# A change to a kernel

A Trainium2 kernel in raw Bass. Each change is traced through the code before it is run; then its result is given, and at the end why.

## The kernel

This version passes the check below. Parts that the changes do not touch are left out, as marked.

~~~python
from contextlib import ExitStack
import concourse.bass as bass
from concourse import mybir
F32 = mybir.dt.float32
BF16 = mybir.dt.bfloat16
FP16 = mybir.dt.float16
U32 = mybir.dt.uint32
ALU = mybir.AluOpType
ACT = mybir.ActivationFunctionType
AX = mybir.AxisListType
P = 128
RING = 4
X_RING = 3
EPS = 1e-5
def preact_involution_kernel(nc, x, dw, a1, gam1, bet1, mu1, var1, pw, a2, gam2, bet2, mu2, var2, W, b, out):
    B, C, H, WD = x.shape
    KK = 9
    NPIX = H * WD
    TILES = B * C // P
    ROWS = 7
    CH = ROWS * WD
    CHUNKS = H // ROWS
    QUARTERS = CHUNKS // 2
    QP = 2 * CH
    QR = 2 * ROWS
    HP, WP = H + 2, WD + 2
    UNITS = QUARTERS * KK
    SLOTS = 3
    JOBS = CHUNKS // 2
    N_GROUP = 2 * NPIX
# ... lines 31 to 37 stand in the diff
        def sb(name, shape, dt):
            return ctx.enter_context(nc.sbuf_tensor(name, shape, dt))
        def sem(name):
            return ctx.enter_context(nc.semaphore(name))
        xb = sb("xb", [P, X_RING, NPIX], F32)
        signs = sb("signs", [P, 2, HP, WP], BF16)
# ... lines 44 to 50 stand in the diff
        ident = sb("ident", [P, P], FP16)
        ident_bf = sb("ident_bf", [P, P], BF16)
        pw_k = sb("pw_k", [P, P], BF16)
        dw_diag = sb("dw_diag", [P, KK, P], BF16)
        pw_block = sb("pw_block", [P, P], BF16)
        pw_a = sb("pw_a", [P, P], BF16)
        pw_b = sb("pw_b", [P, P], BF16)
        ident_sg = sb("ident_sg", [P, P], BF16)
        pw_a_sg = sb("pw_a_sg", [P, P], BF16)
        pw_b_sg = sb("pw_b_sg", [P, P], BF16)
        ident_f32 = sb("ident_f32", [P, P], F32)
        w_t = sb("w_t", [P, KK, C], F32)
        bias = sb("bias", [P, KK], F32)
        col = sb("col", [P, 30], F32)
        minus_half = sb("minus_half", [P, 2], F32)
        minus_k_terms = sb("minus_k_terms", [P, 1], BF16)
        dws = sb("dws", [P, KK], F32)
        RAW = KK * C + C + 2 * KK + 10
        raw = prod[:, 0, 0, 0:RAW]
        LARGE = KK * C + KK
        w_raw, b_raw = raw[:, 0:KK * C], raw[:, KK * C:LARGE]
# ... lines 72 to 78 stand in the diff
         SG, NTAU, A_SC, B_SC, A_BI, B_BI,
         HALF_T0, NEG_HALF_T0, KEEP_A, KEEP_B, STEP_A, STEP_B, W_A, W_B,
         TMP, VE1, VE2,
         SGD, NEG_D, S2_SG, NEG_K, NEG_DK, Z_BI) = range(30)
        SUM0, SH0, NM0, SQ0, SHV0, VAR0, RP0, R0, ZS, ZB, INVZ, RATIO, NEG_ZS, HALF_B = range(14)
        SUM1, SH1, NM1, SQ1, SHV1, VARIANCE1, RP1, QS, QB, B4, INV1, QS_ZS, MEAN1, CEN1 = range(14, 28)
        sums = sb("sums", [P, 2, JOBS], F32)
        scaled = sb("scaled", [P, JOBS], F32)
        def c_(n):
            return col[:, n:n + 1]
        def two(n):
# ... lines 90 to 100 stand in the diff
        sum0_done, nm0_done, sq0_done, var0_done, r0_done = sem("sum0_done"), sem("nm0_done"), sem("sq0_done"), sem("var0_done"), sem("r0_done")
        signs_done, inv_z_done, ratio_done = sem("signs_done"), sem("inv_z_done"), sem("ratio_done")
        sum1_done, nm1_done, sq1_done, var1_done, r1_done = sem("sum1_done"), sem("nm1_done"), sem("sq1_done"), sem("var1_done"), sem("r1_done")
        shuffled = [sem(f"shuffled_{name}") for name in ("mean0", "var0", "mean1", "var1")]
        pow0_done, pow1_done, r0_step, r1_step = sem("pow0_done"), sem("pow1_done"), sem("r0_step"), sem("r1_step")
        last_summed = sem("last_summed")
        q_done, inverse_done, b4_done = sem("q_done"), sem("inverse_done"), sem("b4_done")
        mirrored = [sem("mirrored0"), sem("mirrored1")]
        dw_ready, ab_done, pw_ready, relu_done, h_ready, x1_done = (
            sem("dw_ready"), sem("ab_done"), sem("pw_ready"), sem("relu_done"), sem("h_ready"), sem("x1_done"))
        taps_ready, prod_done = sem("taps_ready"), sem("prod_done")
        summed67, summed45, summed36, summed = sem("summed67"), sem("summed45"), sem("summed36"), sem("summed")
        folded, paired = [sem(f"folded{i}") for i in range(BUFS)], sem("paired")
        mean_added, summed67_first = sem("mean_added"), sem("summed67_first")
        stored = [sem("stored0"), sem("stored1")]
        def wait(eng, s, value):
            if value > 0:
                eng.wait_ge(s, value)
        class Tile:
            def __init__(self, n):
                self.n, self.slot, self.x_slot, self.par = n, n % RING, n % X_RING, n % 2
                self.first, self.last = n == 0, n == TILES - 1
            def count(self, per, plus=0):
# ... lines 124 to 165 stand in the diff
                else:
                    sp.wait_ge(summed, quarter(t, qq) + 1)
                sp.dma_start(out_t[t.n, :, qq * QP:(qq + 1) * QP],
                             ob[:, qq % 2, :]).then_inc(stored[qq % 2], 16)
            def mirror_half(t, half):
                wait(sp, q_done, t.count(2, half + 1))
                for side in range(2):
                    own, other = slice(side * C, side * C + C), slice(P - C - side * C, P - side * C)
# ... lines 174 to 193 stand in the diff
        def _(pool):
# ... lines 195 to 201 stand in the diff
                               pattern=[[-1, P]], channel_multiplier=1).then_inc(ident_ready, 1)
            pool.wait_ge(var_eps_ready, 1)
            pool.tensor_tensor(col[:, RS1:RS2 + 1], col[:, VE1:VE2 + 1], minus_half[:], ALU.pow).then_inc(rs_ready, 1)
            pool.wait_ge(consts_ready, 1)
            def s_(t, n):
                return st[:, t.slot, n:n + 1]
            def rstd(t, shuf, own, other, var, var_done, power, pow_done):
                wait(pool, shuf, t.count(1, 1))
                pool.tensor_scalar(s_(t, var), s_(t, own), s_(t, other), EPS * N_GROUP, ALU.add, ALU.add).then_inc(var_done, 1)
                wait(pool, var_done, t.count(1, 1))
                pool.tensor_tensor(s_(t, power), s_(t, var), minus_half[:, 0:1], ALU.pow).then_inc(pow_done, 1)
            def rstd0(t):
                rstd(t, shuffled[1], SQ0, SHV0, VAR0, var0_done, RP0, pow0_done)
            def rstd1(t):
                rstd(t, shuffled[3], SQ1, SHV1, VARIANCE1, var1_done, RP1, pow1_done)
# ... lines 217 to 242 left out
            def add36(t, qq):
# ... lines 244 to 246 left out
                pool.tensor_tensor(pr[3], pr[3], pr[6], ALU.add).then_inc(summed36, 1)
            def final(t, qq):
                g = quarter(t, qq)
                pr = planes(g)
                wait(pool, stored[qq % 2], t.count(16 * 2, 16 * (qq // 2)))
# ... lines 252 to 293 stand in the diff
                for out_side in range(2):
                    for side in range(2):
# ... lines 296 to 308 stand in the diff
                        own = slice(image * C, image * C + C)
# ... lines 310 to 404 stand in the diff
                acts(s_(t, ZB), s_(t, NM0), ACT.Identity, scale=s_(t, R0), bias=c_(Z_BI))
                acts(s_(t, NEG_ZS), s_(t, ZS), ACT.Copy, scale=-1.0 / N_GROUP).then_inc(r0_done, 1)
                act.wait_ge(r0_done, t.count(1, 1))
                acts(s_(t, HALF_B), s_(t, ZB), ACT.Copy, scale=-0.5 / JOBS)
            def q_pass(t):
                if t.first:
                    act.wait_ge(bias_ready, 1)
                act.wait_ge(pow1_done, t.count(1, 1))
                acts(s_(t, QS), s_(t, RP1), ACT.Copy, scale=float(N_GROUP) ** 0.5).then_inc(r1_step, 1)
                acts(s_(t, MEAN1), s_(t, NM1), ACT.Copy, scale=-1.0)
                act.wait_ge(r1_step, t.count(1, 1))
                acts(s_(t, QS_ZS), s_(t, QS), ACT.Copy, scale=s_(t, ZS))
                acts(s_(t, QB), s_(t, CEN1), ACT.Copy, scale=s_(t, QS)).then_inc(r1_done, 1)
                act.wait_ge(r1_done, t.count(1, 1))
                wait(act, prod_done, t.count(UNITS, -UNITS))
            def q_half(t, half):
                a, z = half * H // 2, (half + 1) * H // 2
                acts(q[:, t.par, 1 + a:1 + z, 1:1 + WD], rows3(xb[:, t.x_slot, :])[:, a:z, :], ACT.Identity,
                     scale=s_(t, QS_ZS), bias=s_(t, QB)).then_inc(q_done, 1)
            def centre_bias(t):
                act.wait_ge(inverse_done, t.count(1, 1))
                acts(s_(t, B4), s_(t, INV1), ACT.Identity, bias=bias[:, 4:5]).then_inc(b4_done, 1)
            def add_mean(t, qq):
                g = quarter(t, qq)
# ... lines 429 to 463 stand in the diff
            steps = [0]
            def then(ins):
                steps[0] += 1
                ins.then_inc(dve_set, 1)
                dve.wait_ge(dve_set, steps[0])
            def s_(t, n):
                return st[:, t.slot, n:n + 1]
            PAIR = [i ^ 1 for i in range(32)]
            def shuffle(t, ready, own, other, shuf):
                wait(dve, ready, t.count(1, 1))
                v.stream_shuffle(s_(t, other), s_(t, own), PAIR).then_inc(shuf, 1)
            def mean0(t):
                shuffle(t, sum0_done, SUM0, SH0, shuffled[0])
            def var0(t):
                shuffle(t, sq0_done, SQ0, SHV0, shuffled[1])
            def mean1(t):
# ... lines 480 to 488 stand in the diff
            then(v.tensor_scalar(c_(SGD), p_(A2), 1.0, -2.0, ALU.is_gt, ALU.mult))
            then(v.tensor_scalar(c_(SGD), c_(SGD), 1.0, None, ALU.add))
            v.tensor_scalar(ident_sg[:], ident[:], c_(SGD), None, ALU.mult).then_inc(signs_ready, 1)
            v.tensor_copy(ident_bf[:], ident[:]).then_inc(signs_ready, 1)
# ... lines 493 to 495 left out
            dve.wait_ge(rs_ready, 1)
            for g, be, mu, rs, s, t in ((GAM1, BET1, MU1, RS1, S1, T1), (GAM2, BET2, MU2, RS2, S2, T2)):
                then(v.tensor_tensor(c_(s), p_(g), c_(rs), ALU.mult))
# ... lines 499 to 505 stand in the diff
            then(v.tensor_scalar(c_(NTAU), c_(NTAU), 1.0, None, ALU.add))
            then(v.tensor_tensor(two(A_SC), two(S1), two(SG), ALU.mult))
            then(v.tensor_scalar(two(A_BI), two(SG), c_(T1), None, ALU.mult))
            then(v.tensor_scalar(c_(HALF_T0), c_(T1), 0.0, 0.5, ALU.is_equal, ALU.mult))
            v.tensor_scalar(c_(NEG_HALF_T0), c_(HALF_T0), -1.0, None, ALU.mult)
            v.tensor_scalar(two(KEEP_A), two(A_BI), 0.0, None, ALU.is_le)
            v.tensor_scalar(c_(TMP), c_(HALF_T0), -1.0, 1.0, ALU.mult, ALU.add)
            then(v.tensor_scalar(two(STEP_A), two(A_SC), 0.0, c_(HALF_T0), ALU.not_equal, ALU.mult))
# ... lines 514 to 520 stand in the diff
            then(v.tensor_tensor(c_(NEG_K), c_(NEG_K), c_(STEP_A), ALU.add))
            then(v.tensor_tensor(minus_k_terms[:], c_(NEG_K), c_(STEP_B), ALU.add))
            then(v.tensor_scalar(c_(NEG_D), p_(A2), -1.0, None, ALU.add))
# ... lines 524 to 549 stand in the diff
            def ratio(t):
                dve.wait_ge(inv_z_done, t.count(1, 1))
                v.tensor_scalar(s_(t, RATIO), s_(t, INVZ), c_(S2_SG), None, ALU.mult).then_inc(ratio_done, 1)
            def x1_sum(t, j):
                if j == 0:
# ... lines 555 to 561 stand in the diff
                v.reciprocal(s_(t, INV1), s_(t, QS)).then_inc(inverse_done, 1)
            def product(t, u):
                qq, k = divmod(u, KK)
                dy, dx = divmod(k, 3)
                if u == 0:
                    dve.wait_ge(q_done, t.count(2, 2))
                if u == 4:
                    dve.wait_ge(b4_done, t.count(1, 1))
                g = quarter(t, qq)
                if k == 0:
                    wait(dve, folded[g % BUFS], 16 * (g // BUFS))
                if k == 3:
# ... lines 574 to 580 stand in the diff
                    psum.rearrange("p j (a b) -> p j a b", b=WD),
                    s_(t, B4) if k == 4 else bias[:, k:k + 1],
                    q[:, t.par, r:r + QR, dx:dx + WD].rearrange("p (j a) b -> p j a b", j=2),
                    ALU.add, ALU.mult).then_inc(prod_done, 1)
            def pair(t, qq):
                g = quarter(t, qq)
                if on_pool(g):
# ... lines 588 to 594 stand in the diff
                pr = prod[:, g % BUFS, :, :]
                dve.wait_ge(prod_done, KK * (g + 1))
                v.tensor_tensor(pr[:, 0:3, :], pr[:, 0:3, :], pr[:, 3:6, :], ALU.add).then_inc(last_summed, 1)
                dve.wait_ge(last_summed, 1)
                dve.wait_ge(mean_added, g // 2 + 1)
                v.tensor_tensor(pr[:, 0:3, :], pr[:, 0:3, :], pr[:, 6:9, :], ALU.add).then_inc(last_summed, 1)
                dve.wait_ge(last_summed, 2)
                v.tensor_tensor(pr[:, 0, :], pr[:, 0, :], pr[:, 1, :], ALU.add).then_inc(last_summed, 1)
# ... lines 603 to 649 stand in the diff
MEAN_DELAY = 11
ADD45_DELAY = 18
ADD36_DELAY = 20
OUT_DELAY = 22
# ... lines 654 to 672 left out
~~~

## The check

Each version is built for the chip and then run in the instruction-level simulator with its race detector on. The run must end, and the outputs must be finite and agree with the reference within bounds. A version can fail by a data race, a semaphore race, a deadlock, NaN or inf, wrong values, a read of memory that it has not written, or a refusal by the build. The simulator fills memory that was never written with NaN and refuses most reads of bytes that still belong to an earlier tile.

## Change 1, to the kernel above

~~~diff
--- before.py
+++ after.py
@@ -31,7 +31,7 @@
     BUFS = 3
     PLANES = 9
     PAIR_K = KK - 1
-    assert P == 2 * C and UNITS % SLOTS == 0 and CH <= 512
+    assert P == 2 * C and CH <= 512
     x_t = x.rearrange("(n s) c h w -> n (s c) (h w)", s=2)
     out_t = out.rearrange("(n s) c h w -> n (s c) (h w)", s=2)
     with ExitStack() as ctx:
@@ -44,7 +44,7 @@
         q = sb("q", [P, 2, HP, WP], F32)
         mirror = sb("mirror", [P, 2, QUARTERS, ROWS, WP], F32)
         unused = sb("unused", [P, NPIX], BF16)
-        ab = sb("ab", [P, 2, 2, CH], BF16)
+        ab = sb("ab", [P, 2, 2, 2, CH], BF16)
         prod = sb("prod", [P, BUFS, PLANES, QP], F32)
         ob = sb("ob", [P, 2, QP], F32)
         st = sb("st", [P, RING, 28], F32)
@@ -72,7 +72,7 @@
         pw_raw, dw_raw = raw[:, LARGE:LARGE + C], raw[:, LARGE + C:LARGE + C + KK]
         prm = raw[:, RAW - 10:RAW]
         tap_ps = ctx.enter_context(nc.psum_tensor("tap_ps", [P, SLOTS, 2, 512], F32))
-        conv_ps = ctx.enter_context(nc.psum_tensor("conv_ps", [P, 2, 512], F32))
+        dw_ps = ctx.enter_context(nc.psum_tensor("dw_ps", [P, 2, 512], F32))
         A1, GAM1, BET1, MU1, VAR1, A2, GAM2, BET2, MU2, VAR2 = range(10)
         (RS1, RS2,
          S1, SA, T1, S2, T2,
@@ -90,11 +90,10 @@
             return col[:, n:n + 2]
         def p_(n):
             return prm[:, n:n + 1]
-        params_in, bn2_in, weights_in = sem("params_in"), sem("bn2_in"), sem("weights_in")
-        w_in, w_both_in = sem("w_in"), sem("w_both_in")
+        signed_in, bn1_in, bn2_in, w_in = sem("signed_in"), sem("bn1_in"), sem("bn2_in"), sem("w_in")
         ident_ready, pads_ready, half_ready = sem("ident_ready"), sem("pads_ready"), sem("half_ready")
         pool_set, dve_set, act_set = sem("pool_set"), sem("dve_set"), sem("act_set")
-        var_eps_ready, rs_ready, signs_ready = sem("var_eps_ready"), sem("rs_ready"), sem("signs_ready")
+        var_eps_ready, rs_ready, signs_ready, signs_set = sem("var_eps_ready"), sem("rs_ready"), sem("signs_ready"), sem("signs_set")
         bias_ready, w_turned, pw_turned, k_ready, pwk_ready = sem("bias_ready"), sem("w_turned"), sem("pw_turned"), sem("k_ready"), sem("pwk_ready")
         consts_ready, w_copied = sem("consts_ready"), sem("w_copied")
         x_loaded = [sem(f"x_loaded{i}") for i in range(X_RING)]
@@ -124,42 +123,60 @@
                 return self.n * per + plus
             def rounds(self, per=16):
                 return (self.n // X_RING + 1) * per
-        def program(step):
-            for i in range(-3, TILES + 1):
-                step(*(Tile(i + d) if 0 <= i + d < TILES else None for d in range(-1, 4)))
+        def tiles(place, g, delay=0):
+            for n in range(TILES):
+                if UNITS * n + EARLY.get(n, {}).get(place, COURSE[place]) + delay == g:
+                    yield Tile(n)
+        def jobs(g, delay):
+            for j in range(JOBS):
+                for t in tiles(f"job{j}", g, delay):
+                    yield t, j
+        def quarters(g, delay):
+            qq, rest = divmod(g - delay, KK)
+            if not rest and 0 <= qq < TILES * QUARTERS:
+                yield Tile(qq // QUARTERS), qq % QUARTERS
+        def taps(g):
+            if 0 <= g < TILES * UNITS:
+                yield Tile(g // UNITS), g % UNITS
+        units = range(-2 * UNITS - 4, TILES * UNITS + 2 * UNITS)
         def quarter(t, qq):
             return t.n * QUARTERS + qq
         def on_pool(g):
             return g % 2 == 1
         def planes(g):
             return [prod[:, g % BUFS, n, :] for n in range(PLANES)]
-        def due(u, delay, first, every, count, now, later):
-            for piece in range(count):
-                at = first + every * piece + delay
-                tile = now if at < UNITS else later
-                if tile and at % UNITS == u:
-                    yield tile, piece
-        def jobs_due(u, delay, mid, front):
-            return due(u, delay, FIRST_JOB, JOB_EVERY, JOBS, front, mid)
-        def quarters_due(u, delay, done, taps):
-            return due(u, delay, 0, KK, QUARTERS, taps, done)
+        def slots_in_turn():
+            freed, holder, found = {}, [None] * SLOTS, {}
+            for g in units:
+                for t, j in jobs(g, X1_DELAY):
+                    freed["job", t.count(JOBS, j)] = len(freed)
+                for t, u in taps(g):
+                    if u % KK != PAIR_K or on_pool(g // KK):
+                        freed["tap", g] = len(freed)
+                for t, qq in quarters(g, KK):
+                    if not on_pool(quarter(t, qq)):
+                        freed["tap", KK * quarter(t, qq) + PAIR_K] = len(freed)
+            for g in units:
+                uses = [("tap", g) for _ in taps(g)] + [("job", t.count(JOBS, j)) for t, j in jobs(g, PW_DELAY)]
+                for use in uses:
+                    slot = min(range(SLOTS), key=lambda s: freed.get(holder[s], -1))
+                    found[use] = slot, holder[slot]
+                    holder[slot] = use
+            return found
+        slots = slots_in_turn()
         def rows3(ap):
             return ap.rearrange("p (a b) -> p a b", b=WD)
         block = ctx.enter_context(nc.Block())
         @block.sync
         def _(sp):
-            for n, v in enumerate((a1, gam1, bet1, mu1, var1)):
-                sp.dma_start(prm[0:C, n:n + 1], v.rearrange("(c a) -> c a", a=1)).then_inc(params_in, 16)
-            sp.dma_start(pw_raw[0:C, :], pw).then_inc(params_in, 16)
-            sp.dma_start(dw_raw[0:C, :], dw.rearrange("c a i j -> c (a i j)")).then_inc(params_in, 16)
+            sp.dma_start(dw_raw, dw.rearrange("c a i j -> c (a i j)").unsqueeze(0).broadcast_to([2, C, KK])).then_inc(signed_in, 16)
+            sp.dma_start(pw_raw, pw.unsqueeze(0).broadcast_to([2, C, C])).then_inc(signed_in, 16)
             sp.dma_start(xb[:, 0, :], x_t[0]).then_inc(x_loaded[0], 16)
-            sp.dma_start(w_raw[0:C, :].rearrange("c (k i) -> c k i", k=KK), W.rearrange("(c k) i -> c k i", k=KK)).then_inc(w_in, 16)
-            sp.dma_start(b_raw[0:C, :], b.rearrange("(c k) -> c k", k=KK)).then_inc(w_in, 16)
-            sp.wait_ge(params_in, 16 * 7)
-            sp.wait_ge(bn2_in, 16 * 5)
-            sp.dma_start(raw[C:P, LARGE:RAW], raw[0:C, LARGE:RAW]).then_inc(weights_in, 16)
-            sp.wait_ge(w_in, 16 * 2)
-            sp.dma_start(raw[C:P, 0:LARGE], raw[0:C, 0:LARGE]).then_inc(w_both_in, 16)
+            sp.dma_start(w_raw.rearrange("p (k i) -> p k i", k=KK),
+                         W.rearrange("(c k) i -> c k i", k=KK).unsqueeze(0).broadcast_to([2, C, KK, C])).then_inc(w_in, 16)
+            sp.dma_start(b_raw, b.rearrange("(c k) -> c k", k=KK).unsqueeze(0).broadcast_to([2, C, KK])).then_inc(w_in, 16)
+            for n in range(1, X_RING):
+                sp.dma_start(xb[:, n, :], x_t[n]).then_inc(x_loaded[n], 16)
             def store(t, qq):
                 if t.last and qq == QUARTERS - 1:
                     sp.wait_ge(last_summed, 4)
@@ -174,20 +191,20 @@
                     for qq in range(half * 2, half * 2 + 2):
                         first = (2 * qq + side) * ROWS + 1
                         sp.dma_start(mirror[own, t.par, qq, :, :], q[other, t.par, first:first + ROWS, :]).then_inc(mirrored[half], 16)
-            def step(done, taps, mid, front, load):
-                if load and not load.first:
-                    wait(sp, q_done, load.count(2, -4))
-                    sp.dma_start(xb[:, load.x_slot, :],
-                                 x_t[load.n]).then_inc(x_loaded[load.x_slot], 16)
-                for u in range(UNITS):
-                    for t, qq in quarters_due(u, OUT_DELAY + 1, done, taps):
-                        store(t, qq)
-                    for half in range(2):
-                        if mid and u == Q_AT[half] + 1:
-                            if half == 0:
-                                wait(sp, taps_ready, mid.count(UNITS, -UNITS))
-                            mirror_half(mid, half)
-            program(step)
+            def load(t):
+                sp.wait_ge(q_done, t.count(2, 2 - 2 * X_RING))
+                sp.dma_start(xb[:, t.x_slot, :], x_t[t.n]).then_inc(x_loaded[t.x_slot], 16)
+            for g in units:
+                for t, qq in quarters(g, OUT_DELAY + 1):
+                    store(t, qq)
+                for half in range(2):
+                    for t in tiles(f"q{half}", g, 1):
+                        if half == 0:
+                            wait(sp, taps_ready, t.count(UNITS, -UNITS))
+                        mirror_half(t, half)
+                for t in tiles("load", g):
+                    if t.n >= X_RING:
+                        load(t)
             for s in stored:
                 sp.wait_ge(s, 16 * 2 * TILES)
         @block.gpsimd
@@ -195,7 +212,7 @@
             pool.memset(minus_half[:], -0.5).then_inc(pool_set, 1)
             pool.memset(ident[:], 0.0).then_inc(pool_set, 1)
             for n, v in enumerate((a2, gam2, bet2, mu2, var2)):
-                pool.dma_start(prm[0:C, 5 + n:6 + n], v.rearrange("(c a) -> c a", a=1)).then_inc(bn2_in, 16)
+                pool.dma_start(prm[:, 5 + n:6 + n], v.rearrange("(o c a) -> o c a", o=1, a=1).broadcast_to([2, C, 1])).then_inc(bn2_in, 16)
             pool.memset(pw_block[:], 0.0).then_inc(half_ready, 1)
             pool.wait_ge(pool_set, 2)
             pool.affine_select(out=ident[:], in_=ident[:], compare_op=ALU.not_equal, fill=1.0, base=0,
@@ -252,42 +269,49 @@
                 pool.wait_ge(summed45, g + 1)
                 pool.wait_ge(summed36, g + 1)
                 pool.tensor_tensor(ob[:, qq % 2, :], pr[3], pr[4], ALU.add).then_inc(summed, 1)
-            def step(done, taps, mid, front, load):
-                for u in range(UNITS):
-                    for what, delay in ((fold, FOLD_DELAY), (add67, ADD67_DELAY), (add68, ADD68_DELAY), (add45, ADD45_DELAY), (add36, ADD36_DELAY),
-                                        (final, OUT_DELAY)):
-                        for t, qq in quarters_due(u, delay, done, taps):
-                            if not (t.last and qq == QUARTERS - 1):
-                                what(t, qq)
-                    if front and u == R0_AT:
-                        rstd0(front)
-                    if mid and u == R1_AT:
-                        rstd1(mid)
-            program(step)
+            for g in units:
+                for what, delay in ((fold, FOLD_DELAY), (add67, ADD67_DELAY), (add68, ADD68_DELAY), (add45, ADD45_DELAY),
+                                    (add36, ADD36_DELAY), (final, OUT_DELAY)):
+                    for t, qq in quarters(g, delay):
+                        if not (t.last and qq == QUARTERS - 1):
+                            what(t, qq)
+                for t in tiles("rstd0", g):
+                    rstd0(t)
+                for t in tiles("rstd1", g):
+                    rstd1(t)
         @block.tensor
         def _(pe):
             pe.wait_ge(ident_ready, 1)
             pe.wait_ge(signs_ready, 3)
-            pe.matmul(conv_ps[:, 0, 0:P], pw_block[:], ident_bf[:], start=True, stop=True)
-            pe.matmul(conv_ps[:, 0, P:2 * P], pw_block[:], ident_sg[:], start=True, stop=True).then_inc(pw_turned, 1)
-            pe.wait_ge(pwk_ready, 1)
-            pe.matmul(conv_ps[:, 1, 0:1], pw_k[:], minus_k_terms[:], start=True, stop=True).then_inc(k_ready, 1)
-            pe.wait_ge(consts_ready, 1)
+            pe.matmul(tap_ps[:, 2, 0, 0:P], pw_block[:], ident_bf[:], start=True, stop=True)
+            pe.matmul(tap_ps[:, 2, 0, P:2 * P], pw_block[:], ident_sg[:], start=True, stop=True).then_inc(pw_turned, 1)
+            def turn_k():
+                pe.wait_ge(pwk_ready, 1)
+                pe.matmul(tap_ps[:, 2, 1, 0:1], pw_k[:], minus_k_terms[:], start=True, stop=True).then_inc(k_ready, 1)
             def turn_w():
                 pe.wait_ge(bias_ready, 1)
                 for k in range(KK):
                     for side in range(2):
                         own = slice(side * C, side * C + C)
-                        last = pe.matmul(tap_ps[own, 0, k // 8, (k % 8) * C:(k % 8) * C + C], w_raw[own, k * C:k * C + C],
+                        last = pe.matmul(tap_ps[own, 1, k // 8, (k % 8) * C:(k % 8) * C + C], w_raw[own, k * C:k * C + C],
                                          ident_f32[own, own], start=True, stop=True)
                 last.then_inc(w_turned, 1)
+            def wait_slot(kind, number):
+                before = slots[kind, number][1]
+                if before is None:
+                    return
+                was, n = before
+                if was == "job":
+                    pe.wait_ge(x1_done, n + 1)
+                elif n % KK == PAIR_K and not on_pool(n // KK):
+                    pe.wait_ge(paired, n // KK // 2 + 1)
+                else:
+                    pe.wait_ge(prod_done, n + 1)
             def unit(t, u):
                 qq, k = divmod(u, KK)
-                before = t.count(UNITS, u - SLOTS)
-                if before % KK == PAIR_K and not on_pool(before // KK):
-                    wait(pe, paired, before // KK // 2 + 1)
-                else:
-                    wait(pe, prod_done, before + 1)
+                g = t.count(UNITS, u)
+                slot = slots["tap", g][0]
+                wait_slot("tap", g)
                 for half in range(2):
                     if u == half * UNITS // 2:
                         pe.wait_ge(mirrored[half], t.count(64, 64))
@@ -296,13 +320,13 @@
                         own, to = slice(side * C, side * C + C), slice(out_side * C, out_side * C + C)
                         first = (2 * qq + side) * ROWS + 1
                         moving = q[own, t.par, first:first + ROWS, 1:1 + WD] if side == out_side else mirror[own, t.par, qq, :, 1:1 + WD]
-                        mm = pe.matmul(rows3(tap_ps[to, u % SLOTS, side, 0:CH]), w_t[own, k, :], moving, start=True, stop=True)
+                        mm = pe.matmul(rows3(tap_ps[to, slot, side, 0:CH]), w_t[own, k, :], moving, start=True, stop=True)
                 mm.then_inc(taps_ready, 1)
             def depthwise(t, j, taps):
                 if j == 0 and taps.start == 0:
                     pe.wait_ge(signs_done, t.count(1, 1))
                 if taps.start == 0:
-                    wait(pe, x1_done, t.count(JOBS, j))
+                    wait(pe, ab_done, t.count(JOBS, j))
                 for k in taps:
                     dy, dx = divmod(k, 3)
                     for image in range(2):
@@ -310,95 +334,112 @@
                         for chunk in range(2):
                             to = slice(chunk * C, chunk * C + C)
                             first = (2 * j + chunk) * ROWS + dy
-                            mm = pe.matmul(rows3(conv_ps[to, image, 0:CH]), dw_diag[own, k, own],
+                            mm = pe.matmul(rows3(dw_ps[to, image, 0:CH]), dw_diag[own, k, own],
                                            signs[own, t.par, first:first + ROWS, dx:dx + WD],
                                            start=(k == 0), stop=(k == KK - 1))
                 if taps.stop == KK:
                     mm.then_inc(dw_ready, 1)
             def pointwise(t, j):
+                slot = slots["job", t.count(JOBS, j)][0]
+                if t.first and j == 0:
+                    pe.wait_ge(consts_ready, 1)
+                    pe.wait_ge(w_copied, 1)
+                wait_slot("job", t.count(JOBS, j))
                 pe.wait_ge(ab_done, t.count(JOBS, j + 1))
                 for n, pw_n in enumerate((pw_a, pw_b)):
                     for chunk in range(2):
                         own = slice(chunk * C, chunk * C + C)
                         for image in range(2):
                             to = slice(image * C, image * C + C)
-                            mm = pe.matmul(conv_ps[to, chunk, 0:CH], pw_n[own, own], ab[own, n, image, :],
+                            mm = pe.matmul(tap_ps[to, slot, chunk, 0:CH], pw_n[own, own], ab[own, j % 2, n, image, :],
                                            start=(n == 0), stop=(n == 1))
                 mm.then_inc(pw_ready, 1)
             def add_h(t, j):
+                slot = slots["job", t.count(JOBS, j)][0]
                 pe.wait_ge(relu_done, t.count(JOBS, j + 1))
                 for n, pw_n in enumerate((pw_a_sg, pw_b_sg)):
                     for chunk in range(2):
                         own = slice(chunk * C, chunk * C + C)
                         for image in range(2):
                             to = slice(image * C, image * C + C)
-                            mm = pe.matmul(conv_ps[to, chunk, 0:CH], pw_n[own, own], ab[own, n, image, :],
+                            mm = pe.matmul(tap_ps[to, slot, chunk, 0:CH], pw_n[own, own], ab[own, j % 2, n, image, :],
                                            start=False, stop=(n == 1), skip_group_check=True)
                 mm.then_inc(h_ready, 1)
-            def step(done, taps, mid, front, load):
-                for u in range(UNITS):
-                    if mid and mid.first and u == TURN_AT:
-                        turn_w()
-                    if taps and taps.first and u == 0:
-                        pe.wait_ge(w_copied, 1)
-                    if taps:
-                        unit(taps, u)
-                    for part in range(3):
-                        for t, j in jobs_due(u, part, mid, front):
-                            depthwise(t, j, range(3 * part, 3 * part + 3))
-                    for t, j in jobs_due(u, PW_DELAY, mid, front):
-                        pointwise(t, j)
-                    for t, j in jobs_due(u, ADD_H_DELAY, mid, front):
-                        add_h(t, j)
-            program(step)
+            for g in units:
+                for t, u in taps(g):
+                    unit(t, u)
+                for part in range(3):
+                    for t, j in jobs(g, part):
+                        depthwise(t, j, range(3 * part, 3 * part + 3))
+                        if t.first and j == 0 and part == 2:
+                            turn_k()
+                            turn_w()
+                for t, j in jobs(g, PW_DELAY):
+                    pointwise(t, j)
+                for t, j in jobs(g, ADD_H_DELAY):
+                    add_h(t, j)
         @block.scalar
         def _(act):
             def acts(o, i, f, **kw):
                 return nc.scalar.activation(o, i, f, **kw)
-            act.wait_ge(weights_in, 16)
+            for n, v in enumerate((a1, gam1, bet1, mu1, var1)):
+                nc.scalar.dma_start(prm[:, n:n + 1], v.rearrange("(o c a) -> o c a", o=1, a=1).broadcast_to([2, C, 1])).then_inc(bn1_in, 16)
+            act.wait_ge(signed_in, 16 * 2)
             act.wait_ge(half_ready, 1)
             acts(dws[:], dw_raw, ACT.Sign).then_inc(act_set, 1)
             acts(pw_block[0:C, 0:C], pw_raw[0:C, :], ACT.Sign)
             acts(pw_block[C:P, C:P], pw_raw[C:P, :], ACT.Sign).then_inc(signs_ready, 1)
             def s_(t, n):
                 return st[:, t.slot, n:n + 1]
+            junk = [None]
+            def junk_free(done, value):
+                if junk[0]:
+                    act.wait_ge(*junk[0])
+                junk[0] = done, value
             def conv_act(t, j):
                 act.wait_ge(dw_ready, t.count(JOBS, j + 1))
-                acts(ab[:, 0, :, :], conv_ps[:, :, 0:CH], ACT.Sign, scale=c_(A_SC), bias=c_(A_BI))
-                acts(ab[:, 1, :, :], conv_ps[:, :, 0:CH], ACT.Sign, scale=c_(B_SC), bias=c_(B_BI)).then_inc(ab_done, 1)
+                wait(act, h_ready, t.count(JOBS, j - 1))
+                if t.first and j == 0:
+                    act.wait_ge(signs_set, 1)
+                acts(ab[:, j % 2, 0, :, :], dw_ps[:, :, 0:CH], ACT.Sign, scale=c_(A_SC), bias=c_(A_BI))
+                acts(ab[:, j % 2, 1, :, :], dw_ps[:, :, 0:CH], ACT.Sign, scale=c_(B_SC), bias=c_(B_BI)).then_inc(ab_done, 1)
             def relu_act(t, j):
+                slot = slots["job", t.count(JOBS, j)][0]
                 act.wait_ge(pw_ready, t.count(JOBS, j + 1))
-                acts(conv_ps[:, :, 0:CH], conv_ps[:, :, 0:CH], ACT.Relu, scale=c_(NEG_D), bias=c_(NEG_DK)).then_inc(relu_done, 1)
+                bank = tap_ps[:, slot, :, 0:CH]
+                acts(bank, bank, ACT.Relu, scale=c_(NEG_D), bias=c_(NEG_DK)).then_inc(relu_done, 1)
             def sum0(t):
                 act.wait_ge(x_loaded[t.x_slot], t.rounds())
-                wait(act, sq1_done, t.count(1, -1))
+                junk_free(sum0_done, t.count(1, 1))
                 acts(unused[:], xb[:, t.x_slot, :], ACT.Copy, scale=-1.0 / N_GROUP, accum_out=s_(t, SUM0)).then_inc(sum0_done, 1)
             def square0(t):
-                act.wait_ge(shuffled[0], t.count(1, 1))
-                acts(s_(t, NM0), s_(t, SUM0), ACT.Identity, bias=s_(t, SH0)).then_inc(nm0_done, 1)
-                act.wait_ge(nm0_done, t.count(1, 1))
+                junk_free(sq0_done, t.count(1, 1))
                 acts(unused[:], xb[:, t.x_slot, :], ACT.Square, bias=s_(t, NM0), accum_out=s_(t, SQ0)).then_inc(sq0_done, 1)
             def sum1(t):
                 act.wait_ge(x1_done, t.count(JOBS, JOBS))
                 wait(act, sum1_done, t.count(1, 0))
                 acts(scaled[:], sums[:, t.par, :], ACT.Identity, scale=s_(t, NEG_ZS), bias=s_(t, HALF_B),
                      accum_out=s_(t, SUM1)).then_inc(sum1_done, 1)
-            def square1(t, front):
+            def square1(t):
                 act.wait_ge(shuffled[2], t.count(1, 1))
                 acts(s_(t, NM1), s_(t, SUM1), ACT.Identity, bias=s_(t, SH1)).then_inc(nm1_done, 1)
                 act.wait_ge(nm1_done, t.count(2, 1))
                 acts(s_(t, CEN1), s_(t, ZB), ACT.Identity, bias=s_(t, NM1)).then_inc(nm1_done, 1)
                 act.wait_ge(nm1_done, t.count(2, 2))
-                if front:
-                    act.wait_ge(sq0_done, front.count(1, 1))
-                else:
-                    wait(act, sq1_done, t.count(1, 0))
+                junk_free(sq1_done, t.count(1, 1))
                 acts(unused[:], xb[:, t.x_slot, :], ACT.Square, scale=s_(t, ZS), bias=s_(t, CEN1), accum_out=s_(t, SQ1)).then_inc(sq1_done, 1)
             def sign0(t):
+                act.wait_ge(shuffled[0], t.count(1, 1))
+                acts(s_(t, NM0), s_(t, SUM0), ACT.Identity, bias=s_(t, SH0)).then_inc(nm0_done, 1)
+                act.wait_ge(nm0_done, t.count(1, 1))
                 wait(act, dw_ready, t.count(JOBS, -JOBS))
+                if t.first:
+                    act.wait_ge(pads_ready, 8)
                 acts(signs[:, t.par, 1:1 + H, 1:1 + WD], rows3(xb[:, t.x_slot, :]), ACT.Sign, bias=s_(t, NM0)).then_inc(signs_done, 1)
             def scales0(t):
                 act.wait_ge(pow0_done, t.count(1, 1))
+                if t.first:
+                    act.wait_ge(consts_ready, 1)
                 acts(s_(t, R0), s_(t, RP0), ACT.Copy, scale=float(N_GROUP) ** 0.5)
                 acts(s_(t, ZS), s_(t, RP0), ACT.Copy, scale=float(N_GROUP) ** 0.5, bias=1.0).then_inc(r0_step, 1)
                 act.wait_ge(r0_step, t.count(1, 1))
@@ -429,35 +470,22 @@
                 if on_pool(g):
                     act.wait_ge(prod_done, KK * (g + 1))
                     acts(prod[:, g % BUFS, 8, :], prod[:, g % BUFS, 8, :], ACT.Identity, bias=s_(t, MEAN1)).then_inc(mean_added, 1)
-            sum0(Tile(0))
-            square0(Tile(0))
-            act.wait_ge(pads_ready, 2)
-            sign0(Tile(0))
-            act.wait_ge(consts_ready, 1)
-            def step(done, taps, mid, front, load):
-                for u in range(UNITS):
-                    for t, qq in quarters_due(u, MEAN_DELAY, done, taps):
-                        add_mean(t, qq)
-                    for t, j in jobs_due(u, AB_DELAY, mid, front):
-                        conv_act(t, j)
-                    for t, j in jobs_due(u, RELU_DELAY, mid, front):
-                        relu_act(t, j)
-                    if front:
-                        for at, what in ((SUM0_AT, sum0), (SQUARE0_AT, square0), (SIGN0_AT, sign0), (SCALES0_AT, scales0)):
-                            if u == at and not (front.first and what is not scales0):
-                                what(front)
-                    if mid and u == SUM1_AT:
-                        sum1(mid)
-                    if mid and u == B4_AT + 1:
-                        centre_bias(mid)
-                    if mid and u == SQUARE1_AT:
-                        square1(mid, front)
-                    if mid and u == Q_AT[0]:
-                        q_pass(mid)
-                    for half in range(2):
-                        if mid and u == Q_AT[half]:
-                            q_half(mid, half)
-            program(step)
+            for g in units:
+                for t, qq in quarters(g, MEAN_DELAY):
+                    add_mean(t, qq)
+                for t, j in jobs(g, AB_DELAY):
+                    conv_act(t, j)
+                for t, j in jobs(g, RELU_DELAY):
+                    relu_act(t, j)
+                for place, what in (("sum0", sum0), ("sign0", sign0), ("square0", square0), ("scales0", scales0),
+                                    ("sum1", sum1), ("square1", square1), ("q0", q_pass)):
+                    for t in tiles(place, g):
+                        what(t)
+                for half in range(2):
+                    for t in tiles(f"q{half}", g):
+                        q_half(t, half)
+                for t in tiles("inverse", g, 1):
+                    centre_bias(t)
         @block.vector
         def _(dve):
             v = nc.vector
@@ -480,9 +508,12 @@
                 shuffle(t, sum1_done, SUM1, SH1, shuffled[2])
             def var1(t):
                 shuffle(t, sq1_done, SQ1, SHV1, shuffled[3])
-            v.memset(signs[:], 0.0).then_inc(pads_ready, 1)
-            v.memset(q[:], 0.0).then_inc(pads_ready, 1)
-            dve.wait_ge(weights_in, 16)
+            for edge in (signs, q):
+                for line in (0, HP - 1):
+                    v.memset(edge[:, :, line, :], 0.0).then_inc(pads_ready, 1)
+                    v.memset(edge[:, :, 1:HP - 1, line], 0.0).then_inc(pads_ready, 1)
+            dve.wait_ge(bn1_in, 16 * 5)
+            dve.wait_ge(bn2_in, 16 * 5)
             v.tensor_scalar(c_(VE1), p_(VAR1), EPS, None, ALU.add)
             v.tensor_scalar(c_(VE2), p_(VAR2), EPS, None, ALU.add).then_inc(var_eps_ready, 1)
             dve.wait_ge(ident_ready, 1)
@@ -499,7 +530,6 @@
                 then(v.tensor_tensor(c_(TMP), c_(s), p_(mu), ALU.mult))
                 then(v.tensor_tensor(c_(t), p_(be), c_(TMP), ALU.subtract))
             then(v.tensor_tensor(c_(SA), c_(S1), p_(A1), ALU.mult))
-            mean0(Tile(0))
             then(v.tensor_scalar(c_(SG), c_(S1), 0.0, 2.0, ALU.is_ge, ALU.mult))
             then(v.tensor_scalar(c_(SG), c_(SG), -1.0, None, ALU.add))
             then(v.tensor_scalar(c_(NTAU), c_(SA), 0.0, -2.0, ALU.is_ge, ALU.mult))
@@ -514,7 +544,7 @@
             v.tensor_scalar(two(W_A), two(SG), c_(TMP), None, ALU.mult)
             v.scalar_tensor_tensor(c_(A_BI), c_(A_SC), c_(NEG_HALF_T0), c_(A_BI), ALU.mult, ALU.add)
             then(v.scalar_tensor_tensor(c_(B_BI), c_(B_SC), c_(HALF_T0), c_(B_BI), ALU.mult, ALU.add))
-            v.tensor_tensor(two(A_SC), two(A_SC), two(KEEP_A), ALU.mult)
+            v.tensor_tensor(two(A_SC), two(A_SC), two(KEEP_A), ALU.mult).then_inc(signs_set, 1)
             v.tensor_tensor(two(STEP_A), two(STEP_A), two(SG), ALU.mult)
             then(v.tensor_scalar(c_(NEG_K), c_(T1), 0.0, None, ALU.is_gt))
             then(v.scalar_tensor_tensor(c_(NEG_K), c_(T1), 0.0, c_(NEG_K), ALU.is_lt, ALU.subtract))
@@ -524,26 +554,25 @@
             then(v.tensor_tensor(c_(NEG_D), c_(NEG_D), c_(SGD), ALU.mult))
             v.tensor_tensor(c_(S2_SG), c_(S2), c_(SGD), ALU.mult)
             dve.wait_ge(pw_turned, 1)
-            v.tensor_copy(pw_k[:], conv_ps[:, 0, 0:P]).then_inc(pwk_ready, 1)
-            v.tensor_scalar(pw_a[:], conv_ps[:, 0, 0:P], c_(W_A), None, ALU.mult)
-            v.tensor_scalar(pw_b[:], conv_ps[:, 0, 0:P], c_(W_B), None, ALU.mult)
-            v.tensor_scalar(pw_a_sg[:], conv_ps[:, 0, P:2 * P], c_(W_A), None, ALU.mult)
-            v.tensor_scalar(pw_b_sg[:], conv_ps[:, 0, P:2 * P], c_(W_B), None, ALU.mult)
+            v.tensor_copy(pw_k[:], tap_ps[:, 2, 0, 0:P]).then_inc(pwk_ready, 1)
+            v.tensor_scalar(pw_a[:], tap_ps[:, 2, 0, 0:P], c_(W_A), None, ALU.mult)
+            v.tensor_scalar(pw_b[:], tap_ps[:, 2, 0, 0:P], c_(W_B), None, ALU.mult)
+            v.tensor_scalar(pw_a_sg[:], tap_ps[:, 2, 0, P:2 * P], c_(W_A), None, ALU.mult)
+            v.tensor_scalar(pw_b_sg[:], tap_ps[:, 2, 0, P:2 * P], c_(W_B), None, ALU.mult)
             dve.wait_ge(k_ready, 1)
-            then(v.tensor_copy(c_(NEG_K), conv_ps[:, 1, 0:1]))
+            then(v.tensor_copy(c_(NEG_K), tap_ps[:, 2, 1, 0:1]))
             v.tensor_tensor(c_(NEG_DK), c_(NEG_D), c_(NEG_K), ALU.mult)
             then(v.tensor_tensor(c_(TMP), c_(NEG_K), c_(S2), ALU.mult))
             v.tensor_tensor(c_(Z_BI), c_(T2), c_(TMP), ALU.add).then_inc(consts_ready, 1)
             dve.wait_ge(consts_ready, 1)
-            dve.wait_ge(pads_ready, 2)
-            var0(Tile(0))
-            dve.wait_ge(w_both_in, 16)
+            dve.wait_ge(pads_ready, 8)
+            dve.wait_ge(w_in, 16 * 2)
             v.tensor_copy(ident_f32[:], ident[:])
             v.tensor_copy(bias[:], b_raw).then_inc(bias_ready, 1)
             def copy_w():
                 dve.wait_ge(w_turned, 1)
-                v.tensor_copy(w_t[:, 0:8, :].rearrange("p k c -> p (k c)"), tap_ps[:, 0, 0, :])
-                v.tensor_copy(w_t[:, 8, :], tap_ps[:, 0, 1, 0:C]).then_inc(w_copied, 1)
+                v.tensor_copy(w_t[:, 0:8, :].rearrange("p k c -> p (k c)"), tap_ps[:, 1, 0, :])
+                v.tensor_copy(w_t[:, 8, :], tap_ps[:, 1, 1, 0:C]).then_inc(w_copied, 1)
             def inv_z(t):
                 dve.wait_ge(r0_step, t.count(1, 1))
                 v.reciprocal(s_(t, INVZ), s_(t, ZS)).then_inc(inv_z_done, 1)
@@ -555,7 +584,8 @@
                     dve.wait_ge(ratio_done, t.count(1, 1))
                 dve.wait_ge(h_ready, t.count(JOBS, j + 1))
                 xj = xb[:, t.x_slot, j * QP:(j + 1) * QP].rearrange("p (a n) -> p a n", a=2)
-                v.scalar_tensor_tensor(xj, conv_ps[:, :, 0:CH], s_(t, RATIO), xj, ALU.mult, ALU.add,
+                slot = slots["job", t.count(JOBS, j)][0]
+                v.scalar_tensor_tensor(xj, tap_ps[:, slot, :, 0:CH], s_(t, RATIO), xj, ALU.mult, ALU.add,
                                        accum_out=sums[:, t.par, j:j + 1]).then_inc(x1_done, 1)
             def centre_bias(t):
                 wait(dve, r1_step, t.count(1, 1))
@@ -574,7 +604,7 @@
                     wait(dve, summed, g - BUFS + 1)
                 dve.wait_ge(taps_ready, t.count(UNITS, u + 1))
                 r = qq * QR + dy
-                psum = tap_ps[:, u % SLOTS, :, 0:CH]
+                psum = tap_ps[:, slots["tap", t.count(UNITS, u)][0], :, 0:CH]
                 place = psum if k == PAIR_K and not on_pool(g) else prod[:, g % BUFS, k, :].rearrange("p (j n) -> p j n", j=2)
                 v.scalar_tensor_tensor(
                     place.rearrange("p j (a b) -> p j a b", b=WD),
@@ -588,7 +618,7 @@
                     return
                 dve.wait_ge(prod_done, KK * (g + 1))
                 into = prod[:, g % BUFS, 7, :].rearrange("p (j n) -> p j n", j=2)
-                v.scalar_tensor_tensor(into, tap_ps[:, (KK * g + PAIR_K) % SLOTS, :, 0:CH], s_(t, MEAN1), into,
+                v.scalar_tensor_tensor(into, tap_ps[:, slots["tap", KK * g + PAIR_K][0], :, 0:CH], s_(t, MEAN1), into,
                                        ALU.add, ALU.add).then_inc(paired, 1)
             def last_quarter(t):
                 ob_n, g = (QUARTERS - 1) % 2, quarter(t, QUARTERS - 1)
@@ -603,47 +633,40 @@
                 dve.wait_ge(last_summed, 3)
                 dve.wait_ge(stored[ob_n], t.count(16 * 2, 16))
                 v.tensor_tensor(ob[:, ob_n, :], pr[:, 2, :], pr[:, 0, :], ALU.add).then_inc(last_summed, 1)
-            def step(done, taps, mid, front, load):
-                for u in range(UNITS):
-                    if mid and mid.first and u == TURN_AT + 2:
-                        copy_w()
-                    for t, j in jobs_due(u, X1_DELAY, mid, front):
-                        x1_sum(t, j)
-                    if taps:
-                        product(taps, u)
-                    for t, qq in quarters_due(u, KK, done, taps):
-                        pair(t, qq)
-                    for at, who, what in ((MEAN0_AT, front, mean0), (VAR0_AT, front, var0), (MEAN1_AT, mid, mean1),
-                                          (VAR1_AT, mid, var1), (B4_AT, mid, centre_bias),
-                                          (INV_Z_AT, front, inv_z), (RATIO_AT, front, ratio)):
-                        if u == at and who and not (who.first and what in (mean0, var0)):
-                            what(who)
-            program(step)
+            for g in units:
+                for t, j in jobs(g, X1_DELAY):
+                    x1_sum(t, j)
+                for t, u in taps(g):
+                    product(t, u)
+                for t, qq in quarters(g, KK):
+                    pair(t, qq)
+                for place, what in (("mean0", mean0), ("var0", var0), ("mean1", mean1), ("var1", var1),
+                                    ("inverse", centre_bias), ("inv_z", inv_z), ("ratio", ratio)):
+                    for t in tiles(place, g):
+                        what(t)
+                        if t.first and what is mean0:
+                            copy_w()
             last_quarter(Tile(TILES - 1))
-FIRST_JOB = 20
-JOB_EVERY = 9
-AB_DELAY = 3
+COURSE = {
+    "load": 3 * -36 - 7, "sum0": -73, "mean0": -72, "sign0": -71, "square0": -64, "var0": -62, "rstd0": -61, "scales0": -59,
+    "inv_z": -57, "ratio": -55, "job0": -50, "job1": -41, "job2": -32, "job3": -23,
+    "sum1": -16, "mean1": -16, "square1": -15, "var1": -13, "rstd1": -12, "q0": -10, "q1": -9, "inverse": -9,
+}
+EARLY = {
+    0: {"sum0": -70, "mean0": -69, "sign0": -68, "square0": -67, "var0": -66, "rstd0": -66, "scales0": -62, "inv_z": -61,
+        "ratio": -60, "job0": -65, "job1": -62, "job2": -59, "job3": -56, "sum1": -48, "mean1": -48, "square1": -47, "var1": -46,
+        "rstd1": -46, "q0": -45, "q1": -44, "inverse": -44},
+    1: {"sum0": -76, "mean0": -75, "sign0": -74, "square0": -73, "var0": -72, "rstd0": -71, "scales0": -70, "inv_z": -69,
+        "ratio": -68, "job0": -32, "job1": -27, "job2": -22, "job3": -17, "sum1": -10, "mean1": -10, "square1": -9, "var1": -8,
+        "rstd1": -8, "q0": -6, "q1": -5, "inverse": -5},
+    2: {"sum0": -64, "mean0": -63, "sign0": -59, "square0": -54, "var0": -52, "rstd0": -51, "scales0": -50, "inv_z": -49,
+        "ratio": -48, "job0": -43, "job1": -36, "job2": -29, "job3": -22},
+}
+AB_DELAY = 1
+RELU_DELAY = 3
 PW_DELAY = 5
-RELU_DELAY = 6
 ADD_H_DELAY = 7
-X1_DELAY = 5
-TURN_AT = 27
-SUM0_AT = 0
-MEAN0_AT = 2
-SQUARE0_AT = 9
-SIGN0_AT = 9
-VAR0_AT = 11
-R0_AT = 13
-SCALES0_AT = 18
-INV_Z_AT = 19
-RATIO_AT = 20
-SUM1_AT = 19
-MEAN1_AT = 18
-SQUARE1_AT = 20
-VAR1_AT = 21
-R1_AT = 22
-Q_AT = (27, 28)
-B4_AT = 29
+X1_DELAY = 6
 FOLD_DELAY = 6
 ADD67_DELAY = 11
 ADD68_DELAY = 14
~~~

### Trace

1. Hunks in order.
- The assert drops `UNITS % SLOTS == 0`.
- `ab` gains a parity dimension, and `conv_ps` becomes `dw_ps`, still two banks.
- Semaphores `signed_in`, `bn1_in` and `signs_set` appear; `params_in`, `weights_in` and `w_both_in` go.
- `program(step)` is replaced by a global counter `g` over `units`, with `COURSE`/`EARLY` places and computed `slots`.
- SP loads the parameters by broadcast straight to 128 partitions and issues x tiles 1 and 2 early; `load` is reworked.
- Pool loads bn2 to all partitions and gets a new loop.
- PE puts the pw turn in `tap_ps` slot 2, turns k into the function `turn_k`, puts turn_w in slot 1, and sends pointwise and add_h to `tap_ps` slots.
- ACT loads bn1, gets `junk_free`, moves the NM0 computation into `sign0`, and loses its prologue calls for tile 0.
- DVE clears edges instead of whole buffers, loses `mean0(Tile(0))` and `var0(Tile(0))` from its prologue, and reads the turned weights from `tap_ps`.
- The constants are new.

2. Sizes. `COURSE` names job0 to job3, so JOBS = 4, CHUNKS = 8, H = 56. A width of 56 fits CH = 392 <= 512. `ab` grows from 3136 to 6272 bytes per partition. The large buffers are xb 37632, signs 13456, q 26912, mirror 12992, unused 6272, ab 6272, prod 84672, ob 6272. The small ones come to roughly 8.1 KB. The total is near 202,600 against about 212,992 usable. PSUM is 6 banks for `tap_ps` and 2 for `dw_ps`, all eight. Space holds.

3. Parameter loads. Destination `dw_raw` is [128, 9] and its source is [2, 64, 9], equal in element count. A zero step in the source is a repeated read, which the DMA page of the Trainium skill allows. Whether the builder accepts unequal ranks with equal counts is not shown; this stays a small build risk. Readers: ACT waits `signed_in` 32 (two DMAs), DVE waits `bn1_in` 80 and `bn2_in` 80 (five each) and `w_in` 32 (two). All are full totals, so no partial count is relied on.

4. Prologue on PE. After `ident_ready` and `signs_ready` 3, two matmuls write `tap_ps[:, 2, 0, ...]` and raise `pw_turned`. The old code then did the k matmul at once. The new code only defines `def turn_k()` there, so `k_ready` is not raised in the prologue. The first statements executed next are those of `for g in units`.

5. When does `turn_k` run? Its only call is under `if t.first and j == 0 and part == 2`, after `depthwise(t, j, range(3 * part, 3 * part + 3))`. Tile 0 has job0 at -65. At g = -65 part 0 calls `depthwise(0, 0, range(0, 3))`; at g = -64 part 1; at g = -63 part 2, and only then `turn_k()`. Taps do not start until g = 0, and no other job is due before -63 (job1 of tile 0 is at -62). PE must therefore pass the part 0 call first.

6. What does that call wait on? `if j == 0 and taps.start == 0: pe.wait_ge(signs_done, t.count(1, 1))`, that is `signs_done` >= 1. It also has `wait(pe, ab_done, 0)`, which is skipped. `signs_done` is raised only by `sign0` on ACT.

7. ACT for tile 0. Its prologue issues DMAs and the Sign activations, with no dependence on k. In the loop, g = -70 runs `sum0`: x_loaded[0] >= 16 is met, `junk[0]` is None, and `sum0_done` becomes 1. At g = -68 `sign0` begins with `act.wait_ge(shuffled[0], t.count(1, 1))`, value 1. Only after that come NM0 and the Sign that raises `signs_done`. The wait `consts_ready` is in `scales0` at -62, later.

8. Who raises `shuffled[0]`? `mean0` on DVE, through `shuffle(t, sum0_done, SUM0, SH0, shuffled[0])`. The prologue call `mean0(Tile(0))` is removed by the diff. The remaining call is in the DVE loop at place "mean0", which for tile 0 is g = -69. That loop stands after the whole DVE prologue.

9. Can DVE reach its loop? The prologue waits `rs_ready` (Pool, fed by `var_eps_ready`, fine) and `pw_turned` (raised in step 4). It copies `pw_k` and raises `pwk_ready`, makes pw_a to pw_b_sg, then meets `dve.wait_ge(k_ready, 1)`. This line is kept as context. `k_ready` comes only from the matmul inside `turn_k`. The queue is in order, so DVE cannot pass.

10. The ring: DVE at `k_ready` needs PE's `turn_k`. PE at `signs_done` needs ACT's `sign0`. ACT at `shuffled[0]` needs DVE's `mean0`, which is behind `k_ready`. Could an unseen line break it? Lines 493 to 495 are unchanged and left out. A second `mean0` of tile 0 there would have run in the old kernel too, raising `shuffled[0]` one count too far for its per-tile waits. Nor can lines in Pool's left-out stretch run usefully: Pool itself stops at `consts_ready`, which DVE raises after `k_ready`. The ring is independent of timing.

11. Is anything broken before the stop? PE writes slot 2 bank 0, and DVE reads it after `pw_turned`. The k bank is separate. The edge memsets of signs and q touch only border lines, and the interior is written by `sign0` and `q_half` before use; `pads_ready` 8 matches 2 x 2 x 2 memsets. ACT's `sum0` reads only xb, after its own load. No race is seen in this stretch.

12. Later places, briefly. Job places ascend: tile 0 at -65..-56, tile 1 at 4..19, tile 2 at 29..50, tile 3 at 58..85, so the cumulative counts keep their order. `ab` parity is guarded by `wait(act, h_ready, t.count(JOBS, j - 1))`: job j may write once job j-2 has finished add_h. `load` of tile 3 waits `q_done` >= 2, both halves of tile 0. `copy_w` after `mean0` waits `w_turned`, from turn_w behind the same depthwise call; with `mean0` already issued, that alone would not close a ring.

13. Weighing. The three-engine ring in steps 5 to 10 is certain on every schedule and is met near the start. The only rival is a build refusal of the broadcast DMA shapes, which no printed line supports. The forecast is a hang, with DVE on `k_ready`, PE on `signs_done` and ACT on `shuffled[0]`.

Verdict before the run: it deadlocks (chance of passing: 4 in 100).

### Result

The version deadlocked.

~~~text
DeadlockException: Deadlock detected!
simulate(): machine quiescent with 45 timeline(s) still parked — deadlock:
  core 0 I-1388: parked on SemWait { wait: SyncWait { sync_type: semaphore, id: 129, ant_name: Some("signs_done"), wait_mode: sem_ge_imm, wait_value: Some(1), wait_reg: None }, receive_overhead_ns: 29 }
  core 0 I-1405: parked on Devic
~~~

## Trying a fix

Step 10 found this ring. The message's I-1388, parked on `signs_done` >= 1, is its PE member, the wait of step 6; the second entry is cut off. The deferred `turn_k` closes it, so the k matmul must precede the depthwise wait, as DVE's unchanged prologue expects.

~~~diff
--- before.py
+++ after.py
@@ -286,7 +286,6 @@
             pe.matmul(tap_ps[:, 2, 0, 0:P], pw_block[:], ident_bf[:], start=True, stop=True)
             pe.matmul(tap_ps[:, 2, 0, P:2 * P], pw_block[:], ident_sg[:], start=True, stop=True).then_inc(pw_turned, 1)
-            def turn_k():
-                pe.wait_ge(pwk_ready, 1)
-                pe.matmul(tap_ps[:, 2, 1, 0:1], pw_k[:], minus_k_terms[:], start=True, stop=True).then_inc(k_ready, 1)
+            pe.wait_ge(pwk_ready, 1)
+            pe.matmul(tap_ps[:, 2, 1, 0:1], pw_k[:], minus_k_terms[:], start=True, stop=True).then_inc(k_ready, 1)
             def turn_w():
                 pe.wait_ge(bias_ready, 1)
@@ -373,5 +372,4 @@
                         depthwise(t, j, range(3 * part, 3 * part + 3))
                         if t.first and j == 0 and part == 2:
-                            turn_k()
                             turn_w()
                 for t, j in jobs(g, PW_DELAY):
~~~

DVE raises `pwk_ready` before waiting on `k_ready`, so PE issues the matmul and DVE reaches `mean0`, which frees `sign0` and the depthwise call. `copy_w` then waits only on `turn_w`, with `mean0` already issued. The k result has its own bank, and slot 2 is reused only after `consts_ready`. The risk is a race or slot ring later in the new schedule, never reached before; the printed places show none. Chance of passing: 83 in 100.

The patched version passed the check.

The pass confirms that issuing the k matmul before PE's loop opens the ring; the order is needed while `mean0` stands behind `k_ready`. It gives up the deferral past tile 0's first `depthwise`. Two words of the cause are false: DVE's prologue is not "unchanged", as it lost `mean0(Tile(0))`, and "must" overlooks the untried cure of restoring that call before `k_ready`. The patched version was not run on a chip.

## Why change 1 failed

The deciding rule comes from the code: each stream runs in order, so an increment that stands behind a wait cannot help to satisfy that wait. Two orders protected these lines before: the k matmul stood in PE's prologue, and `mean0(Tile(0))` stood before DVE's `k_ready` wait. The change gave up both. A chip would hang too; the Trainium skill's hang page lists unsatisfiable semaphore waits as a usual cause. The failing version was not run on a chip.

The trace in hindsight. The forecast before the first run was right. Steps 5 to 10 decided it, and steps 8 and 9 closed the ring. Step 10 also reasoned about left-out lines, and the result agrees with it. Step 2 inferred a width of 56 from unprinted shapes. Step 3's doubt about unequal ranks in the broadcast loads is settled, since the build accepted them and the simulator ran. Step 12's remark on `copy_w` is borne out: the patched version keeps `turn_w()` behind the same `depthwise` call and passed.

To carry over. When an increment moves to a later point in its engine's stream, list every wait that it now stands behind and follow each producer back, checking that none stands behind a wait on the moved increment.
